# A change to a kernel

A Trainium2 kernel in raw Bass. Each change is traced through the code before it is run; then its result is given, and at the end why.

## The reference

~~~python
import numpy as np
import jax
import jax.numpy as jnp
def _softmax(x, axis=-1):
    return jax.nn.softmax(x, axis=axis)
def _gelu(x):
    return jax.nn.gelu(x, approximate=True)
def _silu(x):
    return jax.nn.silu(x)
def _sigmoid(x):
    return jax.nn.sigmoid(x)
def _layernorm(x, axis=-1, eps=1e-05):
    m = jnp.mean(x, axis=axis, keepdims=True)
    v = jnp.var(x, axis=axis, keepdims=True)
    return (x - m) / jnp.sqrt(v + eps)
def _scatter_add(tgt, idx, src, axis=0):
    return tgt.at[idx].add(src)
def _segment_sum(src, seg, n):
    return jax.ops.segment_sum(src, seg, n)
kernel_name = 'mk_adj_ffn_d1_adj_r2_57984c'
def setup_inputs(seed: int=0):
    np.random.seed(seed)
    _w = jnp.asarray
    def _rec_inputs():
        import jax
        import jax.numpy as jnp
        _gk = jax.random.key(seed)
        x = -0.0005207 + 1.001 * jax.random.normal(jax.random.fold_in(_gk, 1), (4096, 128), jnp.float32)
        _a = jax.random.bernoulli(jax.random.fold_in(_gk, 2), 0.00390625, (4096, 4096))
        _a = jnp.logical_or(_a, jnp.swapaxes(_a, -1, -2))
        _a = jnp.logical_or(_a, jnp.eye(4096, dtype=bool))
        _af = _a.astype(jnp.float32)
        _af = _af * jax.random.uniform(jax.random.fold_in(_gk, 3), (4096, 4096), jnp.float32, 0.05, 1)
        adj = _af
        return (x, adj)
    x, adj = _rec_inputs()
    def _L0_gnn_setup():
        import jax, jax.numpy as jnp
        import numpy as np
        N = 4096
        F_IN = 128
        F_OUT = 128
        key = jax.random.key(seed)
        k_x, k_adj, k_kernel, k_bias, k_beta = jax.random.split(key, 5)
        x = jax.random.normal(k_x, (N, F_IN), dtype=jnp.float32)
        adj = jax.random.uniform(k_adj, (N, N), dtype=jnp.float32)
        limit = float(np.sqrt(6.0 / (F_IN + F_OUT)))
        kernel = jax.random.uniform(k_kernel, (F_IN, F_OUT), dtype=jnp.float32, minval=-limit, maxval=limit)
        bias = 0.01 * jax.random.normal(k_bias, (F_OUT,), dtype=jnp.float32)
        beta = 0.01 * jax.random.normal(k_beta, (N,), dtype=jnp.float32)
        return {'x': x, 'adj': adj, 'kernel': kernel, 'bias': bias, 'beta': beta}
    _L0_gnn_all = _L0_gnn_setup()
    _L0_gnn_in = {k: v for k, v in _L0_gnn_all.items() if k in ('kernel', 'bias', 'beta')}
    del _L0_gnn_all
    def _L0_ffn_setup():
        import jax, jax.numpy as jnp
        import numpy as np
        D_IN, D_HID, D_OUT = (128, 256, 128)
        N_EXPERTS, TOP_K = (64, 2)
        B, S = (8, 2048)
        key = jax.random.key(seed)
        ks = jax.random.split(key, 8)
        scale_in = 1.0 / np.sqrt(D_IN)
        scale_hid = 1.0 / np.sqrt(D_HID)
        return {'x': jax.random.normal(ks[0], (B, S, D_IN), dtype=jnp.float32), 'Wr': jax.random.uniform(ks[1], (D_IN, N_EXPERTS), jnp.float32, -scale_in, scale_in), 'br': jax.random.uniform(ks[2], (N_EXPERTS,), jnp.float32, -scale_in, scale_in), 'W1': jax.random.uniform(ks[3], (N_EXPERTS, D_IN, D_HID), jnp.float32, -scale_in, scale_in), 'b1': jax.random.uniform(ks[4], (N_EXPERTS, D_HID), jnp.float32, -scale_in, scale_in), 'W2': jax.random.uniform(ks[5], (N_EXPERTS, D_HID, D_OUT), jnp.float32, -scale_hid, scale_hid), 'b2': jax.random.uniform(ks[6], (N_EXPERTS, D_OUT), jnp.float32, -scale_hid, scale_hid)}
    _L0_ffn_all = _L0_ffn_setup()
    _L0_ffn_in = {k: v for k, v in _L0_ffn_all.items() if k in ('Wr', 'br', 'W1', 'b1', 'W2', 'b2')}
    del _L0_ffn_all
    return {'x': x, 'adj': adj, 'L0_gnn_kernel': _L0_gnn_in['kernel'], 'L0_gnn_bias': _L0_gnn_in['bias'], 'L0_gnn_beta': _L0_gnn_in['beta'], 'L0_ffn_Wr': _L0_ffn_in['Wr'], 'L0_ffn_br': _L0_ffn_in['br'], 'L0_ffn_W1': _L0_ffn_in['W1'], 'L0_ffn_b1': _L0_ffn_in['b1'], 'L0_ffn_W2': _L0_ffn_in['W2'], 'L0_ffn_b2': _L0_ffn_in['b2']}
def reference(x, adj, L0_gnn_kernel, L0_gnn_bias, L0_gnn_beta, L0_ffn_Wr, L0_ffn_br, L0_ffn_W1, L0_ffn_b1, L0_ffn_W2, L0_ffn_b2):
    import jax
    import jax.numpy as jnp
    def _L0_gnn_ref(x, adj, kernel, bias, beta):
        import jax, jax.numpy as jnp
        import numpy as np
        N = 4096
        F_IN = 128
        F_OUT = 128
        scale = jnp.reciprocal(jnp.sum(adj, axis=1) + beta)
        agg = adj @ x + beta[:, None] * x
        return scale[:, None] * agg @ kernel + bias
    def _L0_ffn_ref(x, Wr, br, W1, b1, W2, b2):
        import jax, jax.numpy as jnp
        import numpy as np
        D_IN, D_HID, D_OUT = (128, 256, 128)
        N_EXPERTS, TOP_K = (64, 2)
        B, S = (8, 2048)
        Bx, Sx, D = x.shape
        xf = x.reshape(-1, D)
        T = xf.shape[0]
        E = Wr.shape[1]
        logits = xf @ Wr + br
        topk_logits, topk_idx = jax.lax.top_k(logits, TOP_K)
        gates = jax.nn.softmax(topk_logits, axis=1)
        combine = jnp.zeros((T, E), xf.dtype).at[jnp.arange(T)[:, None], topk_idx].add(gates)
        out = jnp.zeros((T, W2.shape[-1]), xf.dtype)
        for e in range(E):
            h = jax.nn.relu(xf @ W1[e] + b1[e])
            y = h @ W2[e] + b2[e]
            out = out + combine[:, e:e + 1] * y
        return out.reshape(Bx, Sx, -1)
    x = x + _L0_gnn_ref(_layernorm(x, axis=-1), adj, L0_gnn_kernel, L0_gnn_bias, L0_gnn_beta)
    x = x + _L0_ffn_ref(_layernorm(x, axis=-1)[None], L0_ffn_Wr, L0_ffn_br, L0_ffn_W1, L0_ffn_b1, L0_ffn_W2, L0_ffn_b2)[0]
    return x
_drawn_inputs = setup_inputs
def setup_inputs(seed=0):
    import zlib
    import numpy as np
    out = dict(_drawn_inputs(seed))
    spreads = {}
    factors = {'L0_gnn_bias': 2.908, 'L0_gnn_beta': 35.933, 'L0_ffn_b1': 3.96}
    for name, (base, spread) in spreads.items():
        noise = np.random.default_rng([zlib.crc32(name.encode()), seed]).standard_normal(out[name].shape)
        drawn = base * np.exp(spread * noise) if base else spread * noise
        out[name] = jnp.asarray(drawn.astype(out[name].dtype))
    for name, factor in factors.items():
        out[name] = (out[name] * factor).astype(out[name].dtype)
    return out
~~~

## The kernel

This version passes the check below. Parts that the changes do not touch are left out, as marked.

~~~python
from contextlib import ExitStack
import numpy as np
import concourse.bass as bass
from concourse import mybir
ALU = mybir.AluOpType
ACT = mybir.ActivationFunctionType
AX_X = mybir.AxisListType.X
F32 = mybir.dt.float32
F32R = mybir.dt.float32r
BF16 = mybir.dt.bfloat16
I32 = mybir.dt.int32
U32 = mybir.dt.uint32
P = 128
N = 4096
D = 128
H = 256
E = 64
K = 2
EPS = 1e-5
HC = H // P
TILES = N // P
GT = 4
NT = 2 * GT
GN = GT * P
GROUPS = N // GN
CJ = 4
CHUNKS = TILES // CJ
ROW = D + 4
ANSWER = D
EC = E // 8
PADS = ((0, 0, 1, 0, 1, 0, 0, 1), (0, 1, 0, 1, 1, 1, 1, 0))
EXPERT_ROWS = N
NO_ANSWER = 1 << 20
SKIP = 1 << 21
B1_COL = H + HC * D
B2_COL = B1_COL + HC
WCOLS = B2_COL + 1
QUAD = 4
SLOTS = 8
SP_SLOTS = 4
BUFS, DEEP = 2, 4
TILE_CAP = N * K // P + E
OCTETS = TILE_CAP // SLOTS
SPLIT = 7
PARTS = 3
RING = 5
OUT_CH = 4
OUT_STEPS = TILES // OUT_CH
def chunk_no(g, k):
    return g * CHUNKS + k
def is_split(g, k):
    return g > 0 and k < SPLIT
def split_no(g, k):
    return (g - 1) * SPLIT + k
def chunk_of_split(m):
    return chunk_no(m // SPLIT + 1, m % SPLIT)
def slot_of(g, k):
    return chunk_no(g, k) % RING
def landed(g, k):
    return 16 * (chunk_no(g, k) // RING + 1)
def lone_wait(eng, semaphore, value, passed):
    eng.wait_ge(semaphore, value)
    eng.sem_inc(passed, 1)
class Steps:
    def __init__(self, eng, sem):
        self.eng, self.sem, self.n = eng, sem, 0
    def after(self, instruction):
        instruction.then_inc(self.sem, 1)
        self.n += 1
        self.eng.wait_ge(self.sem, self.n)
def program(nc, x, adj_t, gnn_w, gnn_b, beta, wr, br, w_pack, out):
    rows = nc.dram_tensor("dispatched_rows", [E * EXPERT_ROWS, ROW], F32).ap()
    y_tok = nc.dram_tensor("expert_answers", [N * K, D], F32).ap()
    with ExitStack() as ctx:
        def sb(name, shape, dt=F32):
            return ctx.enter_context(nc.sbuf_tensor(name, shape, dt))
        def sem(name):
            return ctx.enter_context(nc.semaphore(name))
        def psum(name, cols):
            return ctx.enter_context(nc.psum_tensor(name, [P, cols], F32))
# ... lines 81 to 89 left out
        wrow_ps = spare_bank
# ... lines 91 to 93 left out
        last_ps = pair
        adj_sb = sb("adj_ring", [P, RING, CJ, GN])
        z_hi = sb("z_hi", [P, SPLIT * CJ, D], F32R)
# ... lines 97 to 99 left out
        x_sb = sb("x_sb", [P, TILES, D])
        z_sb = sb("z_sb", [P, TILES, D])
        gnn_w_sb = sb("gnn_w_sb", [P, D])
        gnn_wd = sb("gnn_w_and_degree", [P, D + 1])
        gnn_b_sb = sb("gnn_b_sb", [P, D])
# ... lines 105 to 107 left out
        ident = sb("ident", [P, P])
        last_row = sb("last_row", [P, P])
        before = sb("before", [P, P], BF16)
        ones_b = sb("ones_b", [P, P], BF16)
        ones_f = sb("ones_f", [P, P])
        iota_e = sb("iota_e", [P, E])
        iota_back = sb("iota_back", [P, 1])
        iota_part = sb("iota_part", [P, 1])
        answer_tab = sb("answer_tab", [P, TILES, K])
        eps_sb = sb("eps_sb", [P, 1])
        pad_row = sb("pad_row", [P, ROW])
        stats = sb("stats", [P, NT, 6])
        mv = sb("mv", [P, NT, 2])
        std = sb("std", [P, NT])
        rstd = sb("rstd", [P, NT])
        shift = sb("shift", [P, GT])
        zi = sb("zi", [P, GT, D])
        diag = sb("diag", [P, GT, P])
        agg_sb = sb("agg_sb", [P, GN])
        scale = sb("scale", [P, 2, 2])
        payload = sb("payload", [P, 2, GT, K, ROW])
# ... lines 129 to 142 left out
        rank = sb("rank", [P, GT * K])
        slot = sb("slot", [P, 2, GT * K], I32)
        spare = sb("spare", [P, E])
        cnt_i = sb("cnt_i", [P, E], I32)
        tiles_i = sb("tiles_i", [P, E], I32)
        tiles_f = sb("tiles_f", [P, E])
        upto = sb("upto", [P, E])
        past = sb("past", [P, E])
        lw = sb("lw", [P, E])
        own_spare = sb("own_spare", [P, E])
        in_use, expert, first, latest, wanted, taken_row, start_row, again = (
            sb(name, [P, 1])[:] for name in ("in_use", "expert", "first", "latest", "wanted", "taken_row", "start_row", "again"))
        lst = sb("lst", [P, 2])
        q_i = sb("q_i", [P, 2], I32)
        again_diag = sb("again_diag", [P, P])
        skip_tab = sb("skip_tab", [P, P + 1])
# ... lines 159 to 161 left out
        def in_ring(cols, pattern, **sizes):
            nonlocal taken
            taken += cols
            assert taken <= RING * CJ * GN
            return ring[:, taken - cols:taken].rearrange(pattern, **sizes)
        w_sb = in_ring(SLOTS * WCOLS, "p (s c) -> p s c", s=SLOTS)
        xin = in_ring(SLOTS * ROW, "p (s c) -> p s c", s=SLOTS)
# ... lines 169 to 171 left out
        ans = sb("ans", [P, SLOTS], I32)
        taken = 0
        y_in = in_ring(TILES * K * D, "p (t k f) -> p t k f", t=TILES, k=K)
        x_first = sem("x_first")
        x_in = sem("x_in")
        params_in = sem("params_in")
        adj_in = [sem(f"adj_in{k}") for k in range(RING)]
        prefilled = sem("prefilled")
        consts = sem("consts")
        ones_ready = sem("ones_ready")
        passed = sem("passed")
        pool_own = sem("pool_own")
        dve_own = sem("dve_own")
        var0 = sem("var0")
        std0 = sem("std0")
        z_ready = sem("z_ready")
        z_hi_ready = sem("z_hi_ready")
        z_lo_ready = sem("z_lo_ready")
        hi_ready = sem("hi_ready")
        lo_ready = sem("lo_ready")
        bias_added = sem("bias_added")
        wrow_done = sem("wrow_done")
        wd_ready = sem("wd_ready")
        chunk_used = sem("chunk_used")
# ... lines 196 to 216 left out
        list_turned = sem("list_turned")
        table_ready = sem("table_ready")
        skip_ready = sem("skip_ready")
# ... lines 220 to 232 left out
        def quads_in_use(eng):
            return eng.value_load(table[1:2, 0:1], min_val=TILE_CAP // 2 // QUAD, max_val=TILE_CAP // QUAD)
# ... lines 235 to 237 left out
        def load_weights(eng, start, s):
            eng.dma_start(w_sb[:, s], w_pack[bass.ds(start // EXPERT_ROWS, 1)].rearrange("a p c -> (a p) c")).then_inc(tile_in[s], 16)
        def load_rows(eng, start, s):
            eng.dma_start(xin[:, s], rows[bass.ds(start, P), :]).then_inc(tile_in[s], 16)
        def load_tile(eng, start, s):
            load_weights(eng, start, s)
            load_rows(eng, start, s)
# ... lines 245 to 264 left out
        SP, ACTIVATION = mybir.EngineType.SP, mybir.EngineType.Activation
        def group(g):
            return slice(g * GT, g * GT + GT)
        block = ctx.enter_context(nc.Block())
        @block.sync
        def _(sp):
            x_tiles = x.rearrange("(t p) f -> p t f", p=P)
            sp.dma_start(x_sb[:, 0:GT], x_tiles[:, 0:GT]).then_inc(x_first, 16)
            def load_chunk(g, k):
                before_n = chunk_no(g, k) - RING
                if before_n >= 0:
                    before_g, before_k = before_n // CHUNKS, before_n % CHUNKS
                    if is_split(before_g, before_k):
                        sp.wait_ge(lo_ready, split_no(before_g, before_k) + 1)
                    else:
                        sp.wait_ge(chunk_used, before_n + 1)
                s = slot_of(g, k)
                sp.dma_start(adj_sb[:, s], adj_t[g, k]).then_inc(adj_in[s], 16)
            for k in range(CHUNKS):
                load_chunk(0, k)
                if k == 0:
                    sp.dma_start(x_sb[:, GT:TILES], x_tiles[:, GT:TILES]).then_inc(x_in, 16)
                if k == 1:
                    sp.dma_start(gnn_w_sb[:], gnn_w).then_inc(params_in, 16)
                    sp.dma_start(beta_sb[:], beta).then_inc(params_in, 16)
                    sp.dma_start(gnn_b_sb[:], gnn_b.partition_broadcast(P)).then_inc(params_in, 16)
                    sp.dma_start(wr_sb[:], wr).then_inc(params_in, 16)
                    sp.dma_start(br_sb[:], br.partition_broadcast(P)).then_inc(params_in, 16)
            sp.wait_ge(consts, 1)
            first_rows = rows.rearrange("(e s) c -> s e c", e=E)[0:P]
            padded = 0
            for g in range(1, GROUPS):
                for k in range(CHUNKS):
                    load_chunk(g, k)
                    for _ in range(PADS[g - 1][k] if g <= len(PADS) else 0):
                        sp.dma_start(first_rows[:, padded:padded + EC],
                                     pad_row[:, None, :].to_broadcast([P, EC, ROW])).then_inc(prefilled, 16)
                        padded += EC
            assert padded == E
            def next_tile(start, turn, s):
                sp.wait_ge(down_done, turn * SLOTS + (s + 1 + DEEP))
                load_tile(sp, start, s)
            sp.wait_ge(table_ready, 1)
# ... lines 308 to 321 left out
                            next_tile(starts[s], turn, s)
            for s in range(SLOTS):
                sp.wait_ge(y_out[s], ((quads + (1 if s < QUAD else 0)) // 2) * 16)
            answers = y_tok.rearrange("(t p k) f -> p t k f", p=P, k=K)
            for c in range(OUT_STEPS):
                sp.dma_start(y_in[:, c * OUT_CH:(c + 1) * OUT_CH], answers[:, c * OUT_CH:(c + 1) * OUT_CH]).then_inc(y_back[c], 16)
            for c in range(OUT_STEPS):
                sp.wait_ge(o_ready, c + 1)
                sp.dma_start(out.rearrange("(t p) f -> p t f", p=P)[:, c * OUT_CH:(c + 1) * OUT_CH],
                             x_sb[:, c * OUT_CH:(c + 1) * OUT_CH]).then_inc(stored, 16)
            sp.wait_ge(stored, 16 * OUT_STEPS)
        @block.gpsimd
        def _(pool):
            own = Steps(pool, pool_own)
            pool.memset(ones_b[:], 1.0).then_inc(ones_ready, 1)
            pool.memset(pad_row[:], 0.0)
            pool.memset(ident[:], 0.0)
            pool.memset(last_row[:], 0.0)
            pool.memset(before[:], 0.0)
            pool.memset(ones_f[:], 1.0)
            pool.memset(seen[:], 0.0)
            pool.memset(eps_sb[:], EPS)
            own.after(pool.memset(payload[:], 0.0))
            pool.memset(pad_row[:, ANSWER:ANSWER + 1], float(NO_ANSWER))
            pool.affine_select(out=ident[:], in_=ident[:], compare_op=ALU.not_equal, fill=1.0, base=0,
                               pattern=[[-1, P]], channel_multiplier=1)
            pool.affine_select(out=last_row[:], in_=last_row[:], compare_op=ALU.not_equal, fill=1.0, base=1 - P,
                               pattern=[[0, P]], channel_multiplier=1)
            pool.affine_select(out=before[:], in_=before[:], compare_op=ALU.is_ge, fill=1.0, base=0,
                               pattern=[[-1, P]], channel_multiplier=1)
            pool.iota(iota_e[:], [[1, E]], base=0, channel_multiplier=0, allow_small_or_imprecise_dtypes=True)
            pool.iota(iota_back[:], [[0, 1]], base=-P, channel_multiplier=1, allow_small_or_imprecise_dtypes=True)
            pool.iota(iota_part[:], [[0, 1]], base=0, channel_multiplier=1, allow_small_or_imprecise_dtypes=True)
            pool.iota(answer_tab[:], [[P * K, TILES], [1, K]], base=0, channel_multiplier=K,
                      allow_small_or_imprecise_dtypes=True)
            own.after(pool.memset(z_sb[:, :, D - 1:D], 1.0))
            own.after(pool.tensor_copy(gnn_wd[:, D:D + 1], last_row[:, 0:1]))
            pool.sem_inc(consts, 1)
            pool.wait_ge(params_in, 16 * 5)
            def add_bias(g):
                pool.wait_ge(z_ready, g * GT + GT)
                xs = x_sb[:, group(g), :]
                pool.tensor_tensor(xs, xs, gnn_b_sb[:, None, :].to_broadcast([P, GT, D]), ALU.add).then_inc(bias_added, 1)
            def low_z(g):
                pool.wait_ge(z_hi_ready, g * GT + GT)
                pool.tensor_tensor(z_lo[:, group(g), :], z_sb[:, group(g), :], z_hi[:, group(g), :].bitcast(F32),
                                   ALU.subtract).then_inc(z_lo_ready, 1)
            for g in range(GROUPS):
                add_bias(g)
                if g < SPLIT:
                    low_z(g)
            def own_rows(g):
                if g > 0:
                    pool.wait_ge(agg_done, g)
                pool.tensor_copy(zi[:], z_sb[:, group(g), :])
                pool.tensor_tensor(diag[:], ident[:, None, :].to_broadcast([P, GT, P]),
                                   beta_sb[:, group(g)].to_broadcast([P, GT, P]), ALU.mult).then_inc(own_ready, 1)
            def dispatch(g):
                b = g % 2
                pool.wait_ge(z1_ready, g + 1)
                pool.tensor_copy(payload[:, b, :, 1, 0:D], payload[:, b, :, 0, 0:D])
                own.after(pool.tensor_copy(payload[:, b, :, :, ANSWER], answer_tab[:, group(g), :]))
                pool.wait_ge(prefilled, 16 * (E // EC))
                pool.wait_ge(slots_ready, g + 1)
                for t in range(GT):
                    for k in range(K):
# ... lines 388 to 408 left out
        @block.scalar
        def _(act):
            act.wait_ge(consts, 1)
            def root_z(step, count):
                act.wait_ge(var0, step + 1)
                nc.scalar.activation(std[:, 0:count], mv[:, 0:count, 1], ACT.Sqrt, bias=eps_sb[:]).then_inc(std0, 1)
            def high_z(first, count):
                act.wait_ge(z_ready, first + count)
                nc.scalar.copy(z_hi[:, first:first + count, :], z_sb[:, first:first + count, :]).then_inc(z_hi_ready, count)
            root_z(0, GT)
            root_z(1, GT)
            high_z(0, NT)
            for i in range(1, TILES // NT):
                root_z(i + 1, NT)
                if i * NT < SPLIT * CJ:
                    high_z(i * NT, min(NT, SPLIT * CJ - i * NT))
            def round_chunk(g, k):
                if g == GROUPS:
                    return
                act.wait_ge(adj_in[slot_of(g, k)], landed(g, k))
                m = split_no(g, k)
                if m >= PARTS:
                    act.wait_ge(chunk_used, chunk_of_split(m - PARTS) + 1)
                nc.scalar.copy(high[:, m % PARTS], adj_sb[:, slot_of(g, k)]).then_inc(hi_ready, 1)
# ... lines 433 to 500 left out
        def _(dve):
            own = Steps(dve, dve_own)
            v = nc.vector
            dve.wait_ge(consts, 1)
            dve.wait_ge(x_first, 16)
            def norm_x(step, first, count):
                for t in range(count):
                    last = v.bn_stats(stats[:, t, :], x_sb[:, first + t, :])
                own.after(last)
                for t in range(count):
                    last = v.bn_aggr(mv[:, t, :], stats[:, t, :])
                last.then_inc(var0, 1)
                dve.wait_ge(std0, step + 1)
                own.after(v.reciprocal(rstd[:, 0:count], std[:, 0:count]))
                for t in range(count):
                    v.tensor_scalar(z_sb[:, first + t, 0:D - 1], x_sb[:, first + t, 0:D - 1], mv[:, t, 0:1], rstd[:, t:t + 1],
                                    ALU.subtract, ALU.mult).then_inc(z_ready, 1)
                dve.wait_ge(z_ready, first + count)
            norm_x(0, 0, GT)
            dve.wait_ge(x_in, 16)
            norm_x(1, GT, GT)
            for i in range(1, TILES // NT):
                norm_x(i + 1, i * NT, NT)
            def low_part(g, k):
                if g == GROUPS:
                    return
                m = split_no(g, k)
                dve.wait_ge(hi_ready, m + 1)
                v.tensor_tensor(low[:, m % PARTS], adj_sb[:, slot_of(g, k)], high[:, m % PARTS].bitcast(F32),
                                ALU.subtract).then_inc(lo_ready, 1)
            def residual(g):
                dve.wait_ge(bias_added, g + 1)
                dve.wait_ge(gnn_done, g + 1)
                own.after(v.reciprocal(scale[:], gnn_ps[:, :, :, D]))
                for t in range(GT):
                    last = v.scalar_tensor_tensor(out=x_sb[:, g * GT + t, :], in0=gnn_ps[:, t // 2, t % 2, 0:D],
                                                  scalar=scale[:, t // 2, t % 2:t % 2 + 1], in1=x_sb[:, g * GT + t, :],
                                                  op0=ALU.mult, op1=ALU.add)
                own.after(last)
                for t in range(GT):
                    last = v.bn_stats(stats[:, t, :], x_sb[:, g * GT + t, :])
                own.after(last)
                for t in range(GT):
                    last = v.bn_aggr(mv[:, t, :], stats[:, t, :])
                last.then_inc(var1, 1)
# ... lines 546 to 567 left out
            def place(g):
                dve.wait_ge(mask_ready, g + 1)
                own.after(v.tensor_reduce(more[:], mask[:].rearrange("p t e -> p e t"), AX_X, ALU.add))
                dve.wait_ge(rank_done, g + 1)
                v.tensor_tensor(seen[:], seen[:], more[:], ALU.add).then_inc(seen_ready, 1)
                for k in range(K):
                    last = v.tensor_tensor(work[:, :, k, :], hot[:, :, k, :], rank_ps, ALU.mult)
                own.after(last)
                own.after(v.tensor_reduce(rank[:], work[:].rearrange("p t k e -> p (t k) e"), AX_X, ALU.add))
                v.scalar_tensor_tensor(out=slot[:, g % 2], in0=chosen[:].rearrange("p t k -> p (t k)"), scalar=float(EXPERT_ROWS),
                                       in1=rank[:], op0=ALU.mult, op1=ALU.add).then_inc(slots_ready, 1)
            dve.wait_ge(wrow_done, 1)
            v.tensor_tensor(gnn_wd[:, 0:D], gnn_w_sb[:], wrow_ps[:, 0:D], ALU.subtract).then_inc(wd_ready, 1)
            for k in range(PARTS):
                low_part(1, k)
            for g in range(1, GROUPS):
# ... lines 584 to 597 left out
            place(GROUPS - 1)
            dve.wait_ge(total_done, 1)
            v.tensor_scalar(spare[:], last_ps[:, 0:E], float(-P), 0.0, ALU.add, ALU.max)
            own.after(v.tensor_scalar(cnt_i[:], last_ps[:, 0:E], float(P - 1), None, ALU.add))
            own.after(v.tensor_scalar(tiles_i[:], cnt_i[:], 7, None, ALU.logical_shift_right))
            own.after(v.tensor_copy(tiles_f[:], tiles_i[:]))
            own.after(v.tensor_tensor_scan(upto[:], tiles_f[:], ones_f[:, 0:E], 0.0, ALU.add, ALU.mult))
# ... lines 605 to 609 left out
            v.tensor_scalar(q_i[:, 1:2], q_i[:, 0:1], 2, None, ALU.logical_shift_right)
            own.after(v.tensor_reduce(expert, past[:], AX_X, ALU.add))
            v.tensor_reduce(first, lw[:], AX_X, ALU.max)
            own.after(v.scalar_tensor_tensor(out=own_spare[:], in0=iota_e[:], scalar=expert, in1=spare[:], op0=ALU.is_equal, op1=ALU.mult))
            own.after(v.tensor_reduce(latest, own_spare[:], AX_X, ALU.add))
            own.after(v.tensor_scalar(wanted, iota_part[:], first, float(P), ALU.subtract, ALU.mult))
            own.after(v.tensor_tensor(taken_row, wanted, latest, ALU.min))
            own.after(v.scalar_tensor_tensor(out=start_row, in0=expert, scalar=float(EXPERT_ROWS), in1=taken_row,
                                             op0=ALU.mult, op1=ALU.add))
            v.tensor_tensor(lst[:, 0:1], start_row, in_use, ALU.mult)
            v.tensor_copy(lst[:, 1:2], q_i[:, 1:2])
            own.after(v.tensor_tensor(again, wanted, taken_row, ALU.subtract))
            own.after(v.tensor_scalar(again, again, float(-P), in_use, ALU.add, ALU.mult))
            own.after(v.tensor_scalar(again_diag[:], ident[:], again, None, ALU.mult))
            dve.sem_inc(list_ready, 1)
            dve.wait_ge(list_turned, 1)
            v.tensor_copy(table[:], last_ps[0:2, 0:P]).then_inc(table_ready, 1)
            v.tensor_scalar(skip_tab[:, 0:P], last_ps[:, P:2 * P], iota_back[:], float(SKIP), ALU.is_gt, ALU.mult).then_inc(skip_ready, 1)
            dve.wait_ge(ex_ready, 1)
            own.after(v.tensor_scalar(den[:], ex[:], 1.0, None, ALU.add))
            own.after(v.reciprocal(den[:], den[:]))
# ... lines 631 to 641 left out
            def relu(turn, s):
                if not isinstance(turn, int) or turn > 0:
                    dve.wait_ge(y_out[s], turn * 16)
                v.tensor_tensor(ans[:, s:s + 1], xin[:, s, ANSWER:ANSWER + 1],
                                skip_tab[:, bass.ds(turn * SLOTS + s, 1)], ALU.add)
                dve.wait_ge(up_done, turn * SLOTS + (s + 1 + BUFS))
                dve.wait_ge(down_done, turn * SLOTS + (s + 1))
                for c in range(HC):
                    last = v.tensor_scalar(h_sb[:, s % DEEP, c, :], up_ps[s % 2][:, c * P:(c + 1) * P],
                                           w_sb[:, s, B1_COL + c:B1_COL + c + 1], 0.0, ALU.add, ALU.max)
                last.then_inc(h_ready, 1)
# ... lines 653 to 674 left out
        def _(pe):
            mm = nc.tensor.matmul
            def warm(products, where):
                for _ in range(products):
                    mm(where[:, 0:512], ones_b[:], ones_b[:, None, :].to_broadcast([P, GT, P]), start=True, stop=True)
# ... lines 680 to 713 left out
            def whole_chunk(g, k, step):
                pe.wait_ge(adj_in[slot_of(g, k)], landed(g, k))
                for u in range(CJ):
                    step(k * CJ + u)
                    last = mm(agg_ps[g % 2][:], z_sb[:, k * CJ + u, :], adj_sb[:, slot_of(g, k), u, :],
                              start=(k + u == 0), stop=False)
                last.then_inc(chunk_used, 1)
# ... lines 721 to 729 left out
                for u in range(CJ):
                    last = mm(agg_ps[g % 2][:], z_hi[:, k * CJ + u, :], low[:, m % PARTS, u, :], start=False, stop=False)
                last.then_inc(chunk_used, 1)
            for k in range(CHUNKS):
                whole_chunk(0, k, lambda j: pe.wait_ge(z_ready, j + 1))
                if k == CHUNKS // 2:
                    pe.wait_ge(params_in, 16 * 5)
                    mm(wrow_ps[:, 0:D], last_row[:], gnn_w_sb[:], start=True, stop=True).then_inc(wrow_done, 1)
            own_product(0)
# ... lines 739 to 758 left out
            warm(13, turn_ps)
            pe.wait_ge(list_ready, 1)
            nc.tensor.transpose(last_ps[0:2, 0:P], lst[:], ident[:])
            mm(last_ps[:, P:2 * P], ones_f[:], again_diag[:], start=True, stop=True).then_inc(list_turned, 1)
            warm(12, turn_ps)
            pe.wait_ge(table_ready, 1)
            pe.wait_ge(skip_ready, 1)
# ... lines 766 to 798 left out
def kernel(x, adj, L0_gnn_kernel, L0_gnn_bias, L0_gnn_beta, L0_ffn_Wr, L0_ffn_br, L0_ffn_W1, L0_ffn_b1, L0_ffn_W2, L0_ffn_b2):
    import concourse.bacc as bacc
    from concourse.bass_utils import run_bass_kernel_spmd
    a = np.asarray
    adj_t = a(adj).reshape(GROUPS, GN, CHUNKS, CJ, P).transpose(0, 2, 4, 3, 1)
    w1 = a(L0_ffn_W1)
    w2 = a(L0_ffn_W2).reshape(E, HC, P, D).transpose(0, 2, 1, 3).reshape(E, P, HC * D)
    b1 = a(L0_ffn_b1).reshape(E, HC, P).transpose(0, 2, 1)
    b2 = a(L0_ffn_b2).reshape(E, P, 1)
    arrays = {
        "x": a(x), "adj_t": adj_t, "gnn_w": a(L0_gnn_kernel), "gnn_b": a(L0_gnn_bias),
        "beta": a(L0_gnn_beta).reshape(TILES, P).T, "wr": a(L0_ffn_Wr), "br": a(L0_ffn_br),
        "w_pack": np.concatenate([w1, w2, b1, b2], axis=2),
    }
    arrays = {name: np.ascontiguousarray(v) for name, v in arrays.items()}
    nc = bacc.Bacc("TRN2", target_bir_lowering=False, num_devices=1)
    args = [nc.dram_tensor(name, v.shape, mybir.dt.from_np(v.dtype), kind="ExternalInput").ap() for name, v in arrays.items()]
    out = nc.dram_tensor("out", [N, D], F32, kind="ExternalOutput").ap()
# ... lines 817 to 820 left out
~~~

## The check

Each version is built for the chip and then run in the instruction-level simulator with its race detector on. The run must end, and the outputs must be finite and agree with the reference within bounds. A version can fail by a data race, a semaphore race, a deadlock, NaN or inf, wrong values, a read of memory that it has not written, or a refusal by the build. The simulator fills memory that was never written with NaN and refuses most reads of bytes that still belong to an earlier tile.

## Change 1, to the kernel above

~~~diff
--- before.py
+++ after.py
@@ -27,7 +27,9 @@
 CHUNKS = TILES // CJ
 ROW = D + 4
 ANSWER = D
-EC = E // 8
+PAD_DMAS = 8
+PAD_RUN = 8
+PAD_BLOCKS = P // PAD_RUN // PAD_DMAS
 PADS = ((0, 0, 1, 0, 1, 0, 0, 1), (0, 1, 0, 1, 1, 1, 1, 0))
 EXPERT_ROWS = N
 NO_ANSWER = 1 << 20
@@ -44,8 +46,24 @@
 SPLIT = 7
 PARTS = 3
 RING = 5
+BATCHES = ((0, 4), (4, 4), (8, 8), (16, 8), (24, 8))
+X_BEFORE = (1, 3, 4, 5)
 OUT_CH = 4
 OUT_STEPS = TILES // OUT_CH
+def batch_of(j):
+    return max(b for b, (first, _) in enumerate(BATCHES) if first <= j)
+def dve_half(b):
+    first, count = BATCHES[b]
+    return range(first, first + count // 2)
+def act_half(b):
+    first, count = BATCHES[b]
+    return range(first + count // 2, first + count)
+def z_made(j):
+    b = batch_of(j)
+    earlier = BATCHES[b][0] // 2
+    if j in dve_half(b):
+        return "dve", earlier + j - dve_half(b)[0] + 1
+    return "act", earlier + j - act_half(b)[0] + 1
 def chunk_no(g, k):
     return g * CHUNKS + k
 def is_split(g, k):
@@ -115,9 +133,14 @@
         iota_part = sb("iota_part", [P, 1])
         answer_tab = sb("answer_tab", [P, TILES, K])
         eps_sb = sb("eps_sb", [P, 1])
-        pad_row = sb("pad_row", [P, ROW])
+        pad_rows = sb("pad_rows", [P, PAD_RUN * ROW])
         stats = sb("stats", [P, NT, 6])
         mv = sb("mv", [P, NT, 2])
+        stats0 = sb("stats0", [P, 2, NT, 6])
+        mv0 = sb("mv0", [P, TILES, 2])
+        root0 = sb("root0", [P, TILES])
+        rstd0 = sb("rstd0", [P, TILES])
+        shift0_sb = sb("shift0_sb", [P, TILES])
         std = sb("std", [P, NT])
         rstd = sb("rstd", [P, NT])
         shift = sb("shift", [P, GT])
@@ -172,8 +195,7 @@
         ans = sb("ans", [P, SLOTS], I32)
         taken = 0
         y_in = in_ring(TILES * K * D, "p (t k f) -> p t k f", t=TILES, k=K)
-        x_first = sem("x_first")
-        x_in = sem("x_in")
+        x_in = [sem(f"x_in{b}") for b in range(len(BATCHES))]
         params_in = sem("params_in")
         adj_in = [sem(f"adj_in{k}") for k in range(RING)]
         prefilled = sem("prefilled")
@@ -184,12 +206,14 @@
         dve_own = sem("dve_own")
         var0 = sem("var0")
         std0 = sem("std0")
-        z_ready = sem("z_ready")
+        shift0 = sem("shift0")
+        z_by_dve = sem("z_by_dve")
+        z_by_act = sem("z_by_act")
         z_hi_ready = sem("z_hi_ready")
         z_lo_ready = sem("z_lo_ready")
         hi_ready = sem("hi_ready")
         lo_ready = sem("lo_ready")
-        bias_added = sem("bias_added")
+        bias_zero = sem("bias_zero")
         wrow_done = sem("wrow_done")
         wd_ready = sem("wd_ready")
         chunk_used = sem("chunk_used")
@@ -268,8 +292,11 @@
         block = ctx.enter_context(nc.Block())
         @block.sync
         def _(sp):
-            x_tiles = x.rearrange("(t p) f -> p t f", p=P)
-            sp.dma_start(x_sb[:, 0:GT], x_tiles[:, 0:GT]).then_inc(x_first, 16)
+            x_tiles = x.rearrange("(p t) f -> p t f", p=P)
+            def load_x(b):
+                first, count = BATCHES[b]
+                sp.dma_start(x_sb[:, first:first + count], x_tiles[:, first:first + count]).then_inc(x_in[b], 16)
+            load_x(0)
             def load_chunk(g, k):
                 before_n = chunk_no(g, k) - RING
                 if before_n >= 0:
@@ -282,25 +309,28 @@
                 sp.dma_start(adj_sb[:, s], adj_t[g, k]).then_inc(adj_in[s], 16)
             for k in range(CHUNKS):
                 load_chunk(0, k)
-                if k == 0:
-                    sp.dma_start(x_sb[:, GT:TILES], x_tiles[:, GT:TILES]).then_inc(x_in, 16)
+                if k < len(X_BEFORE) - 1:
+                    for b in range(X_BEFORE[k], X_BEFORE[k + 1]):
+                        load_x(b)
                 if k == 1:
+                    sp.wait_ge(bias_zero, 1)
                     sp.dma_start(gnn_w_sb[:], gnn_w).then_inc(params_in, 16)
                     sp.dma_start(beta_sb[:], beta).then_inc(params_in, 16)
-                    sp.dma_start(gnn_b_sb[:], gnn_b.partition_broadcast(P)).then_inc(params_in, 16)
+                    sp.dma_start(gnn_b_sb[P - 1:P, :], gnn_b.partition_broadcast(1)).then_inc(params_in, 16)
                     sp.dma_start(wr_sb[:], wr).then_inc(params_in, 16)
                     sp.dma_start(br_sb[:], br.partition_broadcast(P)).then_inc(params_in, 16)
             sp.wait_ge(consts, 1)
-            first_rows = rows.rearrange("(e s) c -> s e c", e=E)[0:P]
+            blocks = rows.rearrange("(e s r) c -> e s (r c)", e=E, r=PAD_RUN)
             padded = 0
             for g in range(1, GROUPS):
                 for k in range(CHUNKS):
                     load_chunk(g, k)
                     for _ in range(PADS[g - 1][k] if g <= len(PADS) else 0):
-                        sp.dma_start(first_rows[:, padded:padded + EC],
-                                     pad_row[:, None, :].to_broadcast([P, EC, ROW])).then_inc(prefilled, 16)
-                        padded += EC
-            assert padded == E
+                        start = padded // PAD_BLOCKS % 2 * E
+                        sp.dma_start(blocks[:, padded:padded + PAD_BLOCKS],
+                                     pad_rows[start:start + E, None, :].to_broadcast([E, PAD_BLOCKS, PAD_RUN * ROW])).then_inc(prefilled, 16)
+                        padded += PAD_BLOCKS
+            assert padded == P // PAD_RUN
             def next_tile(start, turn, s):
                 sp.wait_ge(down_done, turn * SLOTS + (s + 1 + DEEP))
                 load_tile(sp, start, s)
@@ -322,19 +352,20 @@
                             next_tile(starts[s], turn, s)
             for s in range(SLOTS):
                 sp.wait_ge(y_out[s], ((quads + (1 if s < QUAD else 0)) // 2) * 16)
-            answers = y_tok.rearrange("(t p k) f -> p t k f", p=P, k=K)
+            answers = y_tok.rearrange("(p t k) f -> p t k f", p=P, k=K)
             for c in range(OUT_STEPS):
                 sp.dma_start(y_in[:, c * OUT_CH:(c + 1) * OUT_CH], answers[:, c * OUT_CH:(c + 1) * OUT_CH]).then_inc(y_back[c], 16)
             for c in range(OUT_STEPS):
                 sp.wait_ge(o_ready, c + 1)
-                sp.dma_start(out.rearrange("(t p) f -> p t f", p=P)[:, c * OUT_CH:(c + 1) * OUT_CH],
+                sp.dma_start(out.rearrange("(p t) f -> p t f", p=P)[:, c * OUT_CH:(c + 1) * OUT_CH],
                              x_sb[:, c * OUT_CH:(c + 1) * OUT_CH]).then_inc(stored, 16)
             sp.wait_ge(stored, 16 * OUT_STEPS)
         @block.gpsimd
         def _(pool):
             own = Steps(pool, pool_own)
             pool.memset(ones_b[:], 1.0).then_inc(ones_ready, 1)
-            pool.memset(pad_row[:], 0.0)
+            pool.memset(gnn_b_sb[:], 0.0).then_inc(bias_zero, 1)
+            pool.memset(pad_rows[:], 0.0)
             pool.memset(ident[:], 0.0)
             pool.memset(last_row[:], 0.0)
             pool.memset(before[:], 0.0)
@@ -342,7 +373,7 @@
             pool.memset(seen[:], 0.0)
             pool.memset(eps_sb[:], EPS)
             own.after(pool.memset(payload[:], 0.0))
-            pool.memset(pad_row[:, ANSWER:ANSWER + 1], float(NO_ANSWER))
+            pool.memset(pad_rows[:].rearrange("p (r c) -> p r c", r=PAD_RUN)[:, :, ANSWER:ANSWER + 1], float(NO_ANSWER))
             pool.affine_select(out=ident[:], in_=ident[:], compare_op=ALU.not_equal, fill=1.0, base=0,
                                pattern=[[-1, P]], channel_multiplier=1)
             pool.affine_select(out=last_row[:], in_=last_row[:], compare_op=ALU.not_equal, fill=1.0, base=1 - P,
@@ -352,24 +383,18 @@
             pool.iota(iota_e[:], [[1, E]], base=0, channel_multiplier=0, allow_small_or_imprecise_dtypes=True)
             pool.iota(iota_back[:], [[0, 1]], base=-P, channel_multiplier=1, allow_small_or_imprecise_dtypes=True)
             pool.iota(iota_part[:], [[0, 1]], base=0, channel_multiplier=1, allow_small_or_imprecise_dtypes=True)
-            pool.iota(answer_tab[:], [[P * K, TILES], [1, K]], base=0, channel_multiplier=K,
+            pool.iota(answer_tab[:], [[K, TILES], [1, K]], base=0, channel_multiplier=TILES * K,
                       allow_small_or_imprecise_dtypes=True)
             own.after(pool.memset(z_sb[:, :, D - 1:D], 1.0))
             own.after(pool.tensor_copy(gnn_wd[:, D:D + 1], last_row[:, 0:1]))
             pool.sem_inc(consts, 1)
-            pool.wait_ge(params_in, 16 * 5)
-            def add_bias(g):
-                pool.wait_ge(z_ready, g * GT + GT)
-                xs = x_sb[:, group(g), :]
-                pool.tensor_tensor(xs, xs, gnn_b_sb[:, None, :].to_broadcast([P, GT, D]), ALU.add).then_inc(bias_added, 1)
             def low_z(g):
                 pool.wait_ge(z_hi_ready, g * GT + GT)
                 pool.tensor_tensor(z_lo[:, group(g), :], z_sb[:, group(g), :], z_hi[:, group(g), :].bitcast(F32),
                                    ALU.subtract).then_inc(z_lo_ready, 1)
-            for g in range(GROUPS):
-                add_bias(g)
-                if g < SPLIT:
-                    low_z(g)
+            for g in range(SPLIT):
+                low_z(g)
+            pool.wait_ge(params_in, 16 * 5)
             def own_rows(g):
                 if g > 0:
                     pool.wait_ge(agg_done, g)
@@ -381,7 +406,7 @@
                 pool.wait_ge(z1_ready, g + 1)
                 pool.tensor_copy(payload[:, b, :, 1, 0:D], payload[:, b, :, 0, 0:D])
                 own.after(pool.tensor_copy(payload[:, b, :, :, ANSWER], answer_tab[:, group(g), :]))
-                pool.wait_ge(prefilled, 16 * (E // EC))
+                pool.wait_ge(prefilled, 16 * PAD_DMAS)
                 pool.wait_ge(slots_ready, g + 1)
                 for t in range(GT):
                     for k in range(K):
@@ -409,19 +434,28 @@
         @block.scalar
         def _(act):
             act.wait_ge(consts, 1)
-            def root_z(step, count):
-                act.wait_ge(var0, step + 1)
-                nc.scalar.activation(std[:, 0:count], mv[:, 0:count, 1], ACT.Sqrt, bias=eps_sb[:]).then_inc(std0, 1)
-            def high_z(first, count):
-                act.wait_ge(z_ready, first + count)
-                nc.scalar.copy(z_hi[:, first:first + count, :], z_sb[:, first:first + count, :]).then_inc(z_hi_ready, count)
-            root_z(0, GT)
-            root_z(1, GT)
-            high_z(0, NT)
-            for i in range(1, TILES // NT):
-                root_z(i + 1, NT)
-                if i * NT < SPLIT * CJ:
-                    high_z(i * NT, min(NT, SPLIT * CJ - i * NT))
+            def root_z(b):
+                first, count = BATCHES[b]
+                act.wait_ge(var0, b + 1)
+                nc.scalar.activation(root0[:, first:first + count], mv0[:, first:first + count, 1], ACT.Sqrt,
+                                     bias=eps_sb[:]).then_inc(std0, 1)
+            def make_z(b):
+                act.wait_ge(shift0, b + 1)
+                for t in act_half(b):
+                    nc.scalar.activation(z_sb[:, t, 0:D - 1], x_sb[:, t, 0:D - 1], ACT.Identity,
+                                         bias=shift0_sb[:, t:t + 1], scale=rstd0[:, t:t + 1]).then_inc(z_by_act, 1)
+            def high_z(b):
+                first, count = BATCHES[b]
+                last = min(first + count, SPLIT * CJ)
+                act.wait_ge(z_by_act, (first + count) // 2)
+                act.wait_ge(z_by_dve, (first + count) // 2)
+                nc.scalar.copy(z_hi[:, first:last, :], z_sb[:, first:last, :]).then_inc(z_hi_ready, last - first)
+            root_z(0)
+            for b in range(len(BATCHES)):
+                make_z(b)
+                if b + 1 < len(BATCHES):
+                    root_z(b + 1)
+                high_z(b)
             def round_chunk(g, k):
                 if g == GROUPS:
                     return
@@ -502,25 +536,30 @@
             own = Steps(dve, dve_own)
             v = nc.vector
             dve.wait_ge(consts, 1)
-            dve.wait_ge(x_first, 16)
-            def norm_x(step, first, count):
+            def spread_x(b):
+                first, count = BATCHES[b]
+                dve.wait_ge(x_in[b], 16)
                 for t in range(count):
-                    last = v.bn_stats(stats[:, t, :], x_sb[:, first + t, :])
+                    last = v.bn_stats(stats0[:, b % 2, t, :], x_sb[:, first + t, :])
                 own.after(last)
                 for t in range(count):
-                    last = v.bn_aggr(mv[:, t, :], stats[:, t, :])
+                    last = v.bn_aggr(mv0[:, first + t, :], stats0[:, b % 2, t, :])
                 last.then_inc(var0, 1)
-                dve.wait_ge(std0, step + 1)
-                own.after(v.reciprocal(rstd[:, 0:count], std[:, 0:count]))
-                for t in range(count):
-                    v.tensor_scalar(z_sb[:, first + t, 0:D - 1], x_sb[:, first + t, 0:D - 1], mv[:, t, 0:1], rstd[:, t:t + 1],
-                                    ALU.subtract, ALU.mult).then_inc(z_ready, 1)
-                dve.wait_ge(z_ready, first + count)
-            norm_x(0, 0, GT)
-            dve.wait_ge(x_in, 16)
-            norm_x(1, GT, GT)
-            for i in range(1, TILES // NT):
-                norm_x(i + 1, i * NT, NT)
+            def make_z(b):
+                first, count = BATCHES[b]
+                tiles = slice(first, first + count)
+                dve.wait_ge(std0, b + 1)
+                own.after(v.reciprocal(rstd0[:, tiles], root0[:, tiles]))
+                v.scalar_tensor_tensor(out=shift0_sb[:, tiles], in0=mv0[:, tiles, 0], scalar=-1.0, in1=rstd0[:, tiles],
+                                       op0=ALU.mult, op1=ALU.mult).then_inc(shift0, 1)
+                for t in dve_half(b):
+                    v.tensor_scalar(z_sb[:, t, 0:D - 1], x_sb[:, t, 0:D - 1], mv0[:, t, 0:1], rstd0[:, t:t + 1],
+                                    ALU.subtract, ALU.mult).then_inc(z_by_dve, 1)
+            spread_x(0)
+            for b in range(len(BATCHES)):
+                if b + 1 < len(BATCHES):
+                    spread_x(b + 1)
+                make_z(b)
             def low_part(g, k):
                 if g == GROUPS:
                     return
@@ -529,7 +568,6 @@
                 v.tensor_tensor(low[:, m % PARTS], adj_sb[:, slot_of(g, k)], high[:, m % PARTS].bitcast(F32),
                                 ALU.subtract).then_inc(lo_ready, 1)
             def residual(g):
-                dve.wait_ge(bias_added, g + 1)
                 dve.wait_ge(gnn_done, g + 1)
                 own.after(v.reciprocal(scale[:], gnn_ps[:, :, :, D]))
                 for t in range(GT):
@@ -577,7 +615,8 @@
                 v.scalar_tensor_tensor(out=slot[:, g % 2], in0=chosen[:].rearrange("p t k -> p (t k)"), scalar=float(EXPERT_ROWS),
                                        in1=rank[:], op0=ALU.mult, op1=ALU.add).then_inc(slots_ready, 1)
             dve.wait_ge(wrow_done, 1)
-            v.tensor_tensor(gnn_wd[:, 0:D], gnn_w_sb[:], wrow_ps[:, 0:D], ALU.subtract).then_inc(wd_ready, 1)
+            own.after(v.tensor_tensor(gnn_wd[:, 0:D], gnn_w_sb[:], wrow_ps[:, 0:D], ALU.subtract))
+            v.tensor_tensor(gnn_wd[:, 0:D], gnn_wd[:, 0:D], gnn_b_sb[:], ALU.add).then_inc(wd_ready, 1)
             for k in range(PARTS):
                 low_part(1, k)
             for g in range(1, GROUPS):
@@ -730,8 +769,11 @@
                 for u in range(CJ):
                     last = mm(agg_ps[g % 2][:], z_hi[:, k * CJ + u, :], low[:, m % PARTS, u, :], start=False, stop=False)
                 last.then_inc(chunk_used, 1)
+            def z_here(j):
+                maker, made = z_made(j)
+                pe.wait_ge(z_by_dve if maker == "dve" else z_by_act, made)
             for k in range(CHUNKS):
-                whole_chunk(0, k, lambda j: pe.wait_ge(z_ready, j + 1))
+                whole_chunk(0, k, z_here)
                 if k == CHUNKS // 2:
                     pe.wait_ge(params_in, 16 * 5)
                     mm(wrow_ps[:, 0:D], last_row[:], gnn_w_sb[:], start=True, stop=True).then_inc(wrow_done, 1)
@@ -800,14 +842,14 @@
     import concourse.bacc as bacc
     from concourse.bass_utils import run_bass_kernel_spmd
     a = np.asarray
-    adj_t = a(adj).reshape(GROUPS, GN, CHUNKS, CJ, P).transpose(0, 2, 4, 3, 1)
+    adj_t = a(adj).reshape(P, GROUPS, GT, P, CHUNKS, CJ).transpose(1, 4, 3, 5, 2, 0).reshape(GROUPS, CHUNKS, P, CJ, GN)
     w1 = a(L0_ffn_W1)
     w2 = a(L0_ffn_W2).reshape(E, HC, P, D).transpose(0, 2, 1, 3).reshape(E, P, HC * D)
     b1 = a(L0_ffn_b1).reshape(E, HC, P).transpose(0, 2, 1)
     b2 = a(L0_ffn_b2).reshape(E, P, 1)
     arrays = {
         "x": a(x), "adj_t": adj_t, "gnn_w": a(L0_gnn_kernel), "gnn_b": a(L0_gnn_bias),
-        "beta": a(L0_gnn_beta).reshape(TILES, P).T, "wr": a(L0_ffn_Wr), "br": a(L0_ffn_br),
+        "beta": a(L0_gnn_beta).reshape(P, TILES), "wr": a(L0_ffn_Wr), "br": a(L0_ffn_br),
         "w_pack": np.concatenate([w1, w2, b1, b2], axis=2),
     }
     arrays = {name: np.ascontiguousarray(v) for name, v in arrays.items()}
~~~

### Trace

1. The diff, in order.
- Constants: `EC` gives way to `PAD_DMAS`, `PAD_RUN`, `PAD_BLOCKS`. `BATCHES`, `X_BEFORE` and the helpers `batch_of`, `dve_half`, `act_half`, `z_made` are new.
- SBUF: `pad_row` becomes `pad_rows`. `stats0`, `mv0`, `root0`, `rstd0`, `shift0_sb` are new.
- Semaphores: `x_first`, `x_in`, `z_ready`, `bias_added` go. `x_in[0..4]`, `shift0`, `z_by_dve`, `z_by_act`, `bias_zero` come.
- SP: `x`, `y_tok` and `out` are viewed as `(p t)`. x loads in five DMAs, the bias goes to row 127 only, and pads use `blocks`.
- Pool: memsets of `gnn_b_sb` and `pad_rows`, a new `answer_tab` pattern, `add_bias` removed.
- ACT: makes half of z. DVE: `spread_x`/`make_z`, and the bias is added into `gnn_wd`.
- PE: `z_here`. Host: `adj_t` and `beta` layouts.

2. Do the token layouts agree? `x_sb[p, t]` now holds token 32p+t. The `adj_t` reshape splits a row into (q, g, t) with value 32q+4g+t, and a column into (p, k, u) with value 32p+4k+u. `transpose(1, 4, 3, 5, 2, 0)` gives (g, k, p, u, t, q), and the last two merge into GN as t*128+q. That matches `z_sb[:, k*CJ+u]` on the contraction side and tile t, partition q on the output side. `beta.reshape(P, TILES)` is 32p+t. `answer_tab` is 64p+2t+k = 2*token+k, which is the row of `y_tok` read back by `(p t k)`. Output uses `(p t)`. All five views are one permutation.

3. Do the pads cover 128 rows of each expert? `PAD_BLOCKS` = 128//8//8 = 2. `PADS` has 3+5 = 8 ones, so `padded` ends at 16 = `P // PAD_RUN`, and the assertion holds. `blocks` is [64, 512, 1056]. Trip 0 writes blocks 0:2 from partitions 0:64, trip 1 blocks 2:4 from 64:128, and the last 14:16 from 64:128. Each side is [64, 2, 1056]. Sixteen blocks of 8 rows are 128 rows, written once each. `prefilled` reaches 128 = `16 * PAD_DMAS`, the whole total, so no partial count is trusted. The ANSWER memset follows the zeroing with `own.after` between, and `consts` is raised after later `own.after` waits, before SP reads `pad_rows`.

4. Is the bias algebra right? `last_row` is 1 on partition 127 only, so `wrow_ps` is W[127] on every partition and `gnn_wd[127, 0:D]` becomes zero. `z_sb[..., 127]` is 1, and `gnn_wd[:, D]` selects it, giving the degree. Putting b in row 127 therefore adds degree*b to the product, and `residual` multiplies by the reciprocal of the degree. The result is +b. The inner code of `gnn` is left out, but it multiplies by this same matrix for the degree.

5. Are the `gnn_b_sb` accesses ordered? Pool's memset raises `bias_zero`, and SP waits for it at k = 1 before the DMA into row 127, [1, 128] on both sides. DVE waits `wrow_done`. PE raises that from a matmul behind `pe.wait_ge(params_in, 16 * 5)`, and five DMAs give exactly 80. The second DVE add reads `gnn_wd` after `own.after`, and only it raises `wd_ready`. Pool raises `bias_zero` without waiting on anything, so SP cannot be stuck there.

6. Counts in `z_made`. j=0 gives dve 1, j=1 dve 2, j=2 act 1, j=3 act 2. j=4 is batch 1 with `earlier` 2: dve 3. j=16 is batch 3 with `earlier` 8: dve 9; j=20: act 9. j=31: `earlier` 12, act 16. Each engine writes its halves in ascending order and is the sole incrementer of its semaphore. The Trainium skill states strict FIFO for the ScalarE and VectorE queues, so a count identifies its tile.

7. DVE and ACT by hand. DVE runs spread 0, spread 1, make 0, spread 2, make 1, on to make 4. ACT runs root 0, make 0, root 1, high 0, make 1. ACT root 0 needs `var0` 1 from spread 0. DVE make 0 needs `std0` 1. ACT make 0 needs `shift0` 1, raised after `own.after(v.reciprocal(...))`, so `rstd0` is complete too. Root 1 needs `var0` 2, raised before make 0. At the end, DVE make 4 needs `std0` 5, issued by ACT after make 3, whose `shift0` 4 came earlier. No cycle. SP issues batch 0 first, batches 1 and 2 after chunk 0, 3 after chunk 1 and 4 after chunk 2, all before its first ring wait at k = 5.

8. Same-engine hazards. Could `stats0[:, b % 2]` be overwritten while read? Spread 2 follows make 0, which waited `std0` 1, and that followed `var0` 1, raised by the last aggregate of batch 0. Spread 4 follows make 2 likewise. The removed closing wait on `z_ready` protected shared `mv`/`rstd`; `mv0` and `rstd0` are sliced per tile and written once, so that need is gone. DVE's `tensor_scalar` reads `mv0` only after `std0`, a chain through ACT.

9. Removed Pool waits. `add_bias` used to make Pool wait for all 32 tiles, and `own_rows(7)` reads tiles 28 to 31, which have no z_hi. Is that read still ordered? `low_z(6)` waits `z_hi_ready` 28. Increments are 4, 4, 8, 8, 4, so 28 needs `high_z(4)`, which waits `z_by_act` 16 and `z_by_dve` 16, meaning all 32 tiles. Earlier trips: `low_z(2)` needs 12, met at 16. The moved `params_in` wait still precedes `own_rows` and its read of `beta_sb`.

10. `x_sb` overwritten by `residual` while ACT still reads it for z? `residual` now waits only `gnn_done`. PE's group 0 chunks wait through `z_here` for act 16 and dve 16 before aggregation can finish, and `gnn` consumes that aggregate. `copy_agg` and `gnn` are left out, but `gnn_done` exists to report that product. With no Pool write into `x_sb` any more, the lost `bias_added` wait had nothing else to protect there.

11. Operand legality and space. ACT `Identity` takes [P, 1] SBUF bias and scale, and computes rstd*x - mean*rstd, equal to DVE's form. Its column range 0:127 avoids Pool's ones column, set before `consts`. The DVE additions read SBUF from partition 0. Growth is 3,696 bytes for the pads plus 1,024 for the new tables; the total cannot be formed because declarations are left out. Semaphores grow by five.

12. Weighing. No fault followed from the printed lines. The riskiest access is Pool's read of z tiles 28 to 31 without `add_bias`, closed by the two `(first + count) // 2` waits in `high_z(4)`. The remaining doubt is the unseen SBUF total and unseen lines. The forecast is a pass.

Verdict before the run: it passes the check (chance of passing: 88 in 100).

### Result

The version passed the check.

## Why change 1 passed

A near version produced NaN or inf:

~~~text
NonfiniteError: dispatched_rows has 2772 nan elements, 16.40625%
~~~

From that version to this one (the hunks that bear on the fault; 7 others are left out):

~~~diff
--- before.py
+++ after.py
@@ -28,5 +28,10 @@
 ROW = D + 4
 ANSWER = D
+PAD_DMAS = 8
+PAD_RUN = 8
+PAD_BLOCKS = P // PAD_RUN // PAD_DMAS
+PADS = ((0, 0, 1, 0, 1, 0, 0, 1), (0, 1, 0, 1, 1, 1, 1, 0))
 EXPERT_ROWS = N
+NO_ANSWER = 1 << 20
 SKIP = 1 << 21
 B1_COL = H + HC * D
@@ -125,7 +130,9 @@
         ones_f = sb("ones_f", [P, P])
         iota_e = sb("iota_e", [P, E])
+        iota_back = sb("iota_back", [P, 1])
         iota_part = sb("iota_part", [P, 1])
-        answer_tab = sb("answer_tab", [P, TILES, K], I32)
+        answer_tab = sb("answer_tab", [P, TILES, K])
         eps_sb = sb("eps_sb", [P, 1])
+        pad_rows = sb("pad_rows", [P, PAD_RUN * ROW])
         stats = sb("stats", [P, NT, 6])
         mv = sb("mv", [P, NT, 2])
@@ -196,4 +199,5 @@
         params_in = sem("params_in")
         adj_in = [sem(f"adj_in{k}") for k in range(RING)]
+        prefilled = sem("prefilled")
         consts = sem("consts")
         ones_ready = sem("ones_ready")
@@ -316,7 +320,16 @@
                     sp.dma_start(wr_sb[:], wr).then_inc(params_in, 16)
                     sp.dma_start(br_sb[:], br.partition_broadcast(P)).then_inc(params_in, 16)
+            sp.wait_ge(consts, 1)
+            blocks = rows.rearrange("(e s r) c -> e s (r c)", e=E, r=PAD_RUN)
+            padded = 0
             for g in range(1, GROUPS):
                 for k in range(CHUNKS):
                     load_chunk(g, k)
+                    for _ in range(PADS[g - 1][k] if g <= len(PADS) else 0):
+                        start = padded // PAD_BLOCKS % 2 * E
+                        sp.dma_start(blocks[:, padded:padded + PAD_BLOCKS],
+                                     pad_rows[start:start + E, None, :].to_broadcast([E, PAD_BLOCKS, PAD_RUN * ROW])).then_inc(prefilled, 16)
+                        padded += PAD_BLOCKS
+            assert padded == P // PAD_RUN
             def next_tile(start, turn, s):
                 sp.wait_ge(down_done, turn * SLOTS + (s + 1 + DEEP))
@@ -353,4 +366,5 @@
             pool.memset(ones_b[:], 1.0).then_inc(ones_ready, 1)
             pool.memset(gnn_b_sb[:], 0.0).then_inc(bias_zero, 1)
+            pool.memset(pad_rows[:], 0.0)
             pool.memset(ident[:], 0.0)
             pool.memset(last_row[:], 0.0)
@@ -360,4 +374,5 @@
             pool.memset(eps_sb[:], EPS)
             own.after(pool.memset(payload[:], 0.0))
+            pool.memset(pad_rows[:].rearrange("p (r c) -> p r c", r=PAD_RUN)[:, :, ANSWER:ANSWER + 1], float(NO_ANSWER))
             pool.affine_select(out=ident[:], in_=ident[:], compare_op=ALU.not_equal, fill=1.0, base=0,
                                pattern=[[-1, P]], channel_multiplier=1)
@@ -389,5 +406,6 @@
                 pool.wait_ge(z1_ready, g + 1)
                 pool.tensor_copy(payload[:, b, :, 1, 0:D], payload[:, b, :, 0, 0:D])
-                own.after(pool.tensor_copy(payload[:, b, :, :, ANSWER].bitcast(I32), answer_tab[:, group(g), :]))
+                own.after(pool.tensor_copy(payload[:, b, :, :, ANSWER], answer_tab[:, group(g), :]))
+                pool.wait_ge(prefilled, 16 * PAD_DMAS)
                 pool.wait_ge(slots_ready, g + 1)
                 for t in range(GT):
@@ -671,6 +682,6 @@
                 if not isinstance(turn, int) or turn > 0:
                     dve.wait_ge(y_out[s], turn * 16)
-                v.scalar_tensor_tensor(out=ans[:, s:s + 1], in0=xin[:, s, ANSWER:ANSWER + 1].bitcast(I32), scalar=float(SKIP),
-                                       in1=skip_tab[:, bass.ds(turn * SLOTS + s, 1)], op0=ALU.min, op1=ALU.max)
+                v.tensor_tensor(ans[:, s:s + 1], xin[:, s, ANSWER:ANSWER + 1],
+                                skip_tab[:, bass.ds(turn * SLOTS + s, 1)], ALU.add)
                 dve.wait_ge(up_done, turn * SLOTS + (s + 1 + BUFS))
                 dve.wait_ge(down_done, turn * SLOTS + (s + 1))
~~~

The place most easily broken is the row load. `load_rows` always fetches `rows[bass.ds(start, P), :]`, 128 rows of 132 columns or 16,896 elements, however few tokens the expert received. In the near version nothing fills `dispatched_rows` beforehand. Its message fits one such load: 2,772 / 16,896 is 16.40625%, and 2,772 / 132 is 21 whole rows, so the loaded tile likely held 107 dispatched rows. Its printed `relu` dealt with the surplus at the answer index, by `op0=ALU.min, op1=ALU.max` with `SKIP` and `skip_tab`. The load had already read the unwritten rows.

Here eight DMAs to `blocks[:, padded:padded + PAD_BLOCKS]` write sixteen blocks of 8 rows, which are rows 0 to 127 of all 64 experts, with finite zeros and `NO_ANSWER`.

That is enough because `spare` is max(count - 128, 0) and `taken_row` is the minimum of `wanted` and that value. A fuller expert's last tile therefore moves back onto dispatched rows. An unused list entry is multiplied by `in_use` and starts at row 0, which is also padded.

`pool.wait_ge(prefilled, 16 * PAD_DMAS)`, 128 in all, keeps a late pad from overwriting a payload. The rule on unwritten memory comes from the stated check and the message.

The trace in hindsight. The forecast was right. Step 3 decided most: 16 blocks of 8 rows recount to 128, and `prefilled` to 128. It did not ask why 128 rows per expert suffice; `spare` and `taken_row` answer that. Recounted: `z_hi_ready` 4+4+8+8+4 = 28, `z_by_act` 16 at tile 31, 3,696 and 1,024 bytes, five more semaphores. The riskiest read named in step 12 was not the one the near run exposed. Steps 4 and 10 leaned on the left-out `gnn` and `copy_agg`. The pass settles the unformed SBUF total of step 11, since the version was built for the chip, and for the checker the order of the `x_sb` overwrite in step 10; it does not settle that order for the chip.

To carry over. When a change reshapes the prefill of a scratch table that is later read in fixed-size tiles, recount which rows the fill covers against every start the loads can take, and check that the data writes wait for the whole fill. Masking the index afterwards does not make the unwritten rows safe to load.
